# A change to a kernel

A Trainium2 kernel in raw Bass. Each change is traced through the code before it is run; then its result is given, and at the end why.

## The inputs

From the reference program:

~~~python
kernel_name = 'mk_pixart_resid_d1_seqx_r4_12a65c'
~~~

The reference program's inputs, by name, type and shape:

~~~text
x: float32 [16, 256, 512]
ctx_2048: float32 [16, 256, 512]
itok_B_779_1933: int32 [16]
L0_ffn_Wg: float32 [512, 8]
L0_ffn_w1: float32 [8, 512, 2048]
L0_ffn_w2: float32 [8, 2048, 512]
~~~

## The kernel

This version passes the check below. Parts that the changes do not touch are left out, as marked.

~~~python
from contextlib import ExitStack
import concourse.bass as bass
import numpy as np
from concourse import mybir
F32 = mybir.dt.float32
F32R = mybir.dt.float32r
I32 = mybir.dt.int32
U32 = mybir.dt.uint32
ALU = mybir.AluOpType
ACT = mybir.ActivationFunctionType
AX = mybir.AxisListType.X
P = 128
B, CH, D = 16, 256, 512
HEADS = 8
HD = CH // HEADS
HPG = P // HD
G = B * CH // P
S = B * CH
NC4 = D // P
E, TOPK, FF = 8, 2, 2048
CAP = -(-5 * S * TOPK // (4 * E))
T = 512
TB = T // P
NF = FF // P
ROW = 528
# ... lines 26 to 28 left out
STACK = 3 * HD
COPIES = 6
MROWS = 2 * HPG
PIECES = 16
NRAW = 3
# ... lines 34 to 40 stand in the diff
SLOTS = G
RING = 6
# ... lines 43 to 49 stand in the diff
    return s % 2 == 1 and 0 <= (s - 7) // 2 < B
def disp_tile(disp, n):
    return disp.rearrange("(e n p) w -> e n p w", e=E, p=P)[n // 2, TB * (n % 2):TB * (n % 2) + TB].rearrange(
        "n p w -> p n w")
def bank_turns():
    s_turn, t_turn = {}, {}
    for s in range(SLOTS):
        for c in range(NC4):
            for i in range(HPG):
                if live(s):
                    s_turn["s", s, c, i] = len(s_turn) + 1
                if live(s - 2):
                    t_turn["t", s - 2, c, i] = len(t_turn) + 1
                if i == 1 and c == 2 and live(s - 5):
                    t_turn["x2t", s - 5] = len(t_turn) + 1
                if i == 1 and c == 2 and live(s - 1):
                    t_turn["vt", s - 1] = len(t_turn) + 1
                if i == 1 and c == 3 and (live(s - 5) or pair_in(s)):
# ... lines 68 to 73 stand in the diff
                if i == 2:
                    if c == 0:
                        t_turn["x2t", g - 3] = len(t_turn) + 1
                    if c == 2 and g == G - 2:
# ... lines 78 to 94 stand in the diff
        def sem(name):
# ... lines 96 to 102 stand in the diff
        klen_i = sb("klen_i", [P, B], I32)
        klen_f = sb("klen_f", [P, B])
# ... lines 105 to 110 left out
        e_row0 = sb("e_row0", [P, E])
# ... lines 112 to 116 left out
        totals_f = sb("totals_f", [P, E])
# ... lines 118 to 122 left out
        probs = [sb(f"probs{i}", [P, HPG, D]) for i in range(3)]
        vt = [sb(f"vt{i}", [P, NC4, P]) for i in range(4)]
        qf = sb("qf", [P, D])
# ... lines 126 to 130 left out
        nmax = [sb(f"nmax{i}", [P, NC4, HPG]) for i in range(2)]
        nmax_hl = [sb(f"nmax_hl{i}", [P, NC4, HD]) for i in range(2)]
        nturn = [sb(f"nturn{i}", [P, NC4, HD]) for i in range(2)]
        o_sb = [sb(f"o_sb{i}", [P, D]) for i in range(2)]
# ... lines 135 to 144 left out
        x2t = sb("x2t", [P, D])
        lg = [sb(f"lg{i}", [P, 2, E]) for i in range(2)]
# ... lines 147 to 152 left out
        topi = sb("topi", [P, 2, 8], U32)
        hot = sb("hot", [P, 2, TOPK, E])
        picked = sb("picked", [P, 2, E])
        before = [sb(f"before{i}", [P, 2, E]) for i in range(2)]
# ... lines 157 to 163 left out
        ps_s = [stack.enter_context(nc.psum_tensor(f"ps_s{i}", [P, D], F32)) for i in range(3)]
        ps_t = [stack.enter_context(nc.psum_tensor(f"ps_t{i}", [P, D], F32)) for i in range(3)]
        ps_o = stack.enter_context(nc.psum_tensor("ps_o", [P, D], F32))
        ps_l = stack.enter_context(nc.psum_tensor("ps_l", [P, D], F32))
        klen_ld = sem("klen_ld"); wg_ld = sem("wg_ld")
        zeroed = sem("zeroed")
        pool_const = sem("pool_const")
        dve_const = sem("dve_const")
# ... lines 172 to 183 left out
        qhi_ready = sem("qhi_ready"); khi_ready = sem("khi_ready")
        qlo_ready = sem("qlo_ready"); klo_ready = sem("klo_ready")
# ... lines 186 to 192 stand in the diff
        stat2 = sem("stat2"); var2 = sem("var2"); veps2 = sem("veps2"); rstd2 = sem("rstd2")
        x2_ready = sem("x2_ready"); zeros_ready = sem("zeros_ready")
        lg_saved = sem("lg_saved")
        total_ready = sem("total_ready"); spare_ready = sem("spare_ready")
# ... lines 197 to 202 stand in the diff
            return g // ring + 1
        block = stack.enter_context(nc.Block())
        @block.sync
        def _(sp):
            def maxima_in(g):
                sp.wait_ge(nmax_turned, g + 1)
                for a in range(NC4):
                    for part in range(2):
                        first = HD * a + HPG * part
                        sp.dma_start(qst[g % KR][STACK + part:STACK + part + 1, :, :].bitcast(F32).rearrange(
                                     "o h (i a j) -> o h i a j", i=NC4, a=NC4)[:, :, :, a, :],
                                     nturn[g % 2][first:first + HPG, :, :]).then_inc(mrow_ld[g % KR], 16)
# ... lines 215 to 218 left out
            def rows_out(g):
                sp.wait_ge(x1_ready, g + 1)
                sp.dma_start(out_rows[g * P:g * P + P, :], x1[g % 2][:]).then_inc(x1_st[g % 2], 16)
            for s in range(-3, SLOTS):
                if live(s - 1):
                    maxima_in(s - 1)
                if live(s + 3):
# ... lines 226 to 229 left out
                    if g >= 4:
                        sp.wait_ge(t_done, t_turn["vt", g - 4])
# ... lines 232 to 270 left out
        def _(pool):
# ... lines 272 to 279 left out
            nc.gpsimd.affine_select(out=ident[:], in_=ident[:], compare_op=ALU.not_equal, fill=1.0, base=0,
                                    pattern=[[-1, P]], channel_multiplier=1).then_inc(pool_const, 1)
            nc.gpsimd.affine_select(out=earlier[:], in_=ones[:], compare_op=ALU.is_gt, fill=0.0, base=0,
                                    pattern=[[1, P]], channel_multiplier=-1).then_inc(pool_const, 1)
# ... lines 284 to 329 left out
            for s in range(-2, SLOTS):
                if s == 0:
# ... lines 332 to 334 left out
                    nc.gpsimd.affine_select(out=dims_hd, in_=dims_hd, compare_op=ALU.not_equal, fill=1.0, base=0,
                                            pattern=[[-1, HPG], [0, HD]], channel_multiplier=1).then_inc(dims_made, 1)
# ... lines 337 to 367 left out
                if live(s):
# ... lines 369 to 374 left out
                    nc.gpsimd.tensor_tensor(nmax_hl[s % 2][:, :, HPG:MROWS].bitcast(F32R), nmax[s % 2][:],
                                            nmax_hl[s % 2][:, :, 0:HPG], ALU.subtract).then_inc(nmax_ready, 1)
# ... lines 377 to 392 left out
        def _(act):
            disp_rows = disp.rearrange("(n p) w -> n p w", p=P)
            def keys_high(g):
# ... lines 396 to 398 left out
                nc.scalar.activation(khi[g % 2][:], ct[g % 4][:], ACT.Copy).then_inc(khi_ready, 1)
            def powers(g, c, i):
                n = NC4 * g + c
                k = t_turn["t", g, c, i]
# ... lines 403 to 416 stand in the diff
                if g >= 2:
                    act.wait_ge(x1_ready, g - 1)
                nc.scalar.activation(o_sb[g % 2][:], ps_o[:], ACT.Copy).then_inc(o_saved, 1)
            def row_turned(g):
                k = t_turn["x2t", g]
                act.wait_ge(t_done, k)
                if g == G - 5:
                    act.wait_ge(qlo_ready, G)
                elif g == G - 4:
# ... lines 426 to 432 stand in the diff
                if g < G - 1:
                    act.wait_ge(rt["pr"], n)
                nc.scalar.activation(lexp[:, h, :], lg[n % 2][:, h, :], ACT.Exp, bias=lmax[:, h:h + 1]
                                     ).then_inc(rt["lexp"], 1)
            for s in range(-2, SLOTS):
                for c in range(NC4):
                    if c == 0 and s < 0:
                        keys_high(s + 2)
                    if s == -2 and c == 0:
                        act.wait_ge(dve_const, 1)
                        nc.scalar.activation(sharp[:], klen_f[:], ACT.Ln).then_inc(sharp_ln, 1)
                    for i in range(HPG):
                        if live(s - 2):
                            powers(s - 2, c, i)
                        if i == 1 and c == 2 and live(s - 5):
                            g = s - 5
                            k = t_turn["x2t", g]
# ... lines 450 to 456 stand in the diff
                            g = s - 3
                            act.wait_ge(r_ready, g + 1)
                            if g >= 2:
                                act.wait_ge(s_done, s_turn["r", g - 2])
                            for part in range(2):
                                act.dma_start(r_rows[g % 2][HPG * part:HPG * part + HPG, :].bitcast(F32
# ... lines 463 to 472 left out
                    if c == 0 and live(s - 3):
# ... lines 474 to 477 left out
                        nc.scalar.activation(l_sb[g % 2][:], ps_l[:], ACT.Copy).then_inc(l_saved, 1)
                        act.wait_ge(l_saved, g + 1)
# ... lines 480 to 485 left out
                    if live(s + 2) and c == (1 if s < 0 else 3):
                        g = s + 2
                        act.wait_ge(q_ready, g + 1)
                        nc.scalar.activation(qhi[g % 2][:], qf[:], ACT.Copy).then_inc(qhi_ready, 1)
                if s == 0:
                    act.wait_ge(dims_made, 2)
                    for part in range(2):
                        act.dma_start(to_dims[HPG * part:HPG * part + HPG, :].bitcast(F32), dims[:]).then_inc(dims_st, 16)
                if 1 <= s <= FILLS // 2:
                    if s == 1:
                        act.wait_ge(dve_const, 4)
                    for n in (2 * s - 2, 2 * s - 1):
                        act.dma_start(disp_rows[n], fill[:]).then_inc(fill_st, 16)
            for g in (G - 2, G - 1):
                for c in range(NC4):
                    powers(g, c, 0)
                    powers(g, c, 1)
                    if c == 0:
                        sums_out(g - 1)
                        row_turned(g - 3)
                    if g == G - 2 and c == 2:
                        values(G - 1)
                    if g == G - 1 and c == 1:
                        row_turned(G - 3)
# ... lines 510 to 521 stand in the diff
        @block.vector
        def _(dve):
# ... lines 524 to 533 left out
            def q_scaled(g):
# ... lines 535 to 537 left out
                nc.vector.tensor_scalar(qf[:], xt[g % 4][:], st1[g % 2][:, 6:7], st1[g % 2][:, 10:11],
                                        ALU.subtract, ALU.mult).then_inc(q_ready, 1)
            def x_scaled(g):
                dve.wait_ge(rstd2, g + 1)
                if g >= RING:
                    dve.wait_ge(row_st[g % RING], turns(g - RING, RING) * (16 * TOPK))
                nc.vector.tensor_scalar(xrow[:, g % RING, 0:D], x1[g % 2][:], st2[g % 2][:, 6:7],
                                        st2[g % 2][:, 9:10], ALU.subtract, ALU.mult).then_inc(x2_ready, 1)
# ... lines 546 to 568 left out
            for s in range(-2, SLOTS):
                if s == -1:
# ... lines 571 to 573 left out
                    nc.vector.memset(fill[:], 0.0).then_inc(dve_const, 1)
                    dve.wait_ge(dve_const, 3)
                    nc.vector.memset(fill[:, IDCOL:IDCOL + 1].bitcast(I32), S).then_inc(dve_const, 1)
# ... lines 577 to 579 left out
                    nc.vector.tensor_copy(e_f[:], e_i[:]).then_inc(dve_const, 1)
                    dve.wait_ge(dve_const, 5)
                    nc.vector.tensor_scalar(e_row0[:], e_f[:], float(CAP), None, ALU.mult)
                    nc.vector.tensor_scalar(e_cap[:], e_f[:], float(CAP), float(CAP), ALU.mult, ALU.add)
                    nc.vector.memset(before[0][:, 0, :], 0.0).then_inc(dve_const, 1)
                    dve.wait_ge(dve_const, 6)
                    nc.vector.tensor_copy(before[0][0:1, 0, :], e_row0[0:1, :]).then_inc(rt["start"], 1)
                if s < 0:
                    q_stats(s + 2)
                    q_var(s + 2)
                    if s == -2:
                        dve.wait_ge(sharp_ln, 1)
                        nc.vector.tensor_scalar(sharp[:], sharp[:], SCALE, None, ALU.mult).then_inc(dve_const, 1)
                        dve.wait_ge(dve_const, 2)
                    q_scaled(s + 2)
                    continue
                for c in range(NC4):
                    for i in range(HPG):
                        if live(s):
                            k = s_turn["s", s, c, i]
# ... lines 600 to 606 stand in the diff
                            dve.wait_ge(lg_saved, s - 5)
                            if n >= 2:
                                dve.wait_ge(rt["lexp"], 2 * n - 2)
                            nc.vector.tensor_reduce(lmax[:], lg[(n - 1) % 2][:], AX, ALU.max, negate=True
# ... lines 611 to 630 left out
                        if (c, i) == (1, 0) and pair_in(s):
                            n = (s - 7) // 2 + 1
                            dve.wait_ge(rt["lexp"], 2 * n)
                            nc.vector.reduce_sum(zsum[:], lexp[:], AX).then_inc(rt["zsum"], 1)
# ... lines 635 to 662 left out
                        if (c, i) == (1, 2) and pair_in(s):
                            n = (s - 7) // 2 + 1
                            dve.wait_ge(rt["top"], n * 2)
                            for h in range(2):
                                nc.vector.max_index(topi[:, h, :], top[:, h, :], pr[:, h, :]).then_inc(rt["topi"], 1)
                        if (c, i) == (1, 3) and pair_in(s):
                            n = (s - 7) // 2 + 1
                            dve.wait_ge(rt["topi"], n * 2)
# ... lines 671 to 677 left out
                        if (c, i) == (2, 1) and pair_in(s):
# ... lines 679 to 685 left out
                            nc.vector.tensor_tensor(b[:, 1, :], b[:, 0, :], picked[:, 0, :], ALU.add
                                                    ).then_inc(rt["before"], 1)
                            dve.wait_ge(rt["before"], n)
# ... lines 689 to 691 left out
                            q_scaled(s + 2)
                        if (c, i) == (3, 1) and live(s - 5):
# ... lines 694 to 706 stand in the diff
                            nc.vector.scalar_tensor_tensor(place[:], over[:], float(1 << 20), pos, ALU.mult, ALU.add
                                                           ).then_inc(rt["place"], 1)
                        if (c, i) == (3, 1) and (live(s - 5) or pair_in(s)):
# ... lines 710 to 713 left out
                            dve.sem_inc(s_free, 1)
                        if (c, i) == (1, 1) and live(s - 4):
                            g = s - 4
# ... lines 717 to 729 stand in the diff
                nc.vector.reciprocal(l_sb[g % 2][:], ps_l[:]).then_inc(l_saved, 1)
            def weighed(g):
                if g == G - 4:
# ... lines 733 to 739 stand in the diff
                    dve.wait_ge(l_saved, g + 1)
# ... lines 741 to 746 stand in the diff
                    dve.wait_ge(o_scaled, g - (G - 4))
            def rows_added(g):
                dve.wait_ge(res_ld[g % 4], 16 * turns(g, 4))
                dve.wait_ge(x1_st[g % 2], 16 * turns(g - 2, 2))
                dve.wait_ge(x1_ready, g)
                nc.vector.tensor_tensor(x1[g % 2][:], o_sb[g % 2][:], xres[g % 4][:], ALU.add).then_inc(x1_ready, 1)
                dve.wait_ge(x1_ready, g + 1)
                nc.vector.bn_stats(st2[g % 2][:, 0:6], x1[g % 2][:]).then_inc(stat2, 1)
                dve.wait_ge(stat2, g + 1)
                nc.vector.bn_aggr(st2[g % 2][:, 6:8], st2[g % 2][:, 0:6]).then_inc(var2, 1)
            def logits_out(g):
                k = s_turn["logits", g]
                dve.wait_ge(s_done, k)
# ... lines 760 to 766 stand in the diff
                dve.wait_ge(rt["lexp"], done - (h1 - h0))
                nc.vector.tensor_reduce(lmax[:, h0:h1], lgs[:, h0:h1], AX, ALU.max, negate=True).then_inc(rt["lmax"], 1)
                for h in range(h0, h1):
                    nc.vector.max(top[:, h, :], lgs[:, h, :]).then_inc(rt["top"], 1)
# ... lines 771 to 777 stand in the diff
                                        ALU.is_equal).then_inc(rt["hot"], 1)
                dve.wait_ge(rt["hot"], n)
                nc.vector.tensor_tensor(picked[:, h0:h1], hot[:, h0:h1, 0, :], hot[:, h0:h1, 1, :], ALU.add
                                        ).then_inc(rt["picked"], 1)
                dve.wait_ge(rt["picked"], n)
            def counted_on(n):
                b, b_next = before[(n - 1) % 2], before[n % 2]
                dve.wait_ge(rt["counted"], n - 1)
                nc.vector.tensor_tensor(b[:, 1, :], b[:, 0, :], picked[:, 0, :], ALU.add).then_inc(rt["before"], 1)
                dve.wait_ge(rt["before"], n)
                nc.vector.tensor_tensor(b_next[:, 0, :], b[:, 1, :], picked[:, 1, :], ALU.add).then_inc(rt["counted"], 1)
            def gates_found(n, g, h0, h1):
                dve.wait_ge(rt["lexp"], 2 * min(n, B - 1) + max(n - B + 1, 0))
                nc.vector.reduce_sum(zsum[:, h0:h1], lexp[:, h0:h1], AX).then_inc(rt["zsum"], 1)
                dve.wait_ge(rt["zsum"], n)
                nc.vector.reciprocal(zinv[:, h0:h1], zsum[:, h0:h1]).then_inc(rt["zinv"], 1)
                dve.wait_ge(rt["zinv"], n)
                nc.vector.tensor_tensor(pr[:, h0:h1], lexp[:, h0:h1], bcast(zinv[:, h0:h1], [P, h1 - h0, E]), ALU.mult
                                        ).then_inc(rt["pr"], 1)
                nc.vector.tensor_scalar(xrow[:, g % RING:g % RING + h1 - h0, IDCOL].bitcast(I32),
                                        tok[:, g:g + h1 - h0], 1.0, None, ALU.mult)
                dve.wait_ge(rt["pr"], n)
                gates_out(g, h0, h1)
            def places_out(n, at, h0, h1):
# ... lines 802 to 808 stand in the diff
                nc.vector.scalar_tensor_tensor(place[:, h0:h1], over[:, h0:h1], float(1 << 20), pos, ALU.mult, ALU.add
                                               ).then_inc(rt["place"], 1)
                rows_found(n, h0, h1)
                dve.sem_inc(s_free, 1)
                rows_kept(n, at, h0, h1)
# ... lines 814 to 816 left out
            x_scaled(G - 5)
            maxima_turned(G - 1)
            reciprocal(G - 3)
            weighed(G - 4)
# ... lines 821 to 826 stand in the diff
            x_scaled(G - 4)
            gates_found(B - 2, G - 6, 0, 2)
            places_out(B - 2, (B - 3) % 2, 0, 2)
            x_scaled(G - 3)
            reciprocal(G - 2)
            weighed(G - 2)
            rows_added(G - 2)
# ... lines 834 to 863 stand in the diff
            nc.vector.tensor_tensor(spare_f[:], spare_0[:], bcast(totals_f[:], [P, E, FILLS]), ALU.add
# ... lines 865 to 869 left out
            nc.vector.scalar_tensor_tensor(spare_f[:], spare_over[:], float(1 << 20), spare_f[:], ALU.mult, ALU.add
                                           ).then_inc(spare_ready, 1)
            dve.wait_ge(spare_ready, 3)
            nc.vector.tensor_copy(spare[:], spare_f[:].rearrange("p e n -> p (e n)")).then_inc(spare_ready, 1)
            dve.wait_ge(spare_ready, 4)
# ... lines 875 to 887 stand in the diff
                if c == 0:
                    pe.wait_ge(t_free, t_turn["vt", g])
                    if g >= 1:
                        pe.wait_ge(o_saved, g)
                for h in range(HPG):
                    hd = slice(HD * h, HD * h + HD)
                    nc.tensor.matmul(ps_o[hd, :], vt[g % 4][:, c, hd], probs[n % 3][:, h, :],
                                     start=(c == 0), stop=(c == NC4 - 1))
                if c == 0 and g >= 1:
                    pe.wait_ge(l_saved, g)
                for h in range(HPG):
# ... lines 899 to 904 stand in the diff
                if c == 0 and i == 0:
# ... lines 906 to 908 left out
                bank = t_bank(t_turn["t", g, c, i])
                nc.tensor.matmul(bank[:], kst[g % KR][0:STACK + 2, i, cols],
                                 qst[g % KR][0:STACK + 2, i, :], start=True, stop=True).then_inc(t_done, 1)
            def row_turned(g):
                pe.wait_ge(x2_ready, g + 1)
                bank = t_bank(t_turn["x2t", g])
                for q in range(NC4):
                    done = nc.tensor.transpose(bank[:, P * q:P * q + P], xrow[:, g % RING, P * q:P * q + P], ident[:])
                done.then_inc(t_done, 1)
            def values(g):
                pe.wait_ge(c_ld[g % 4], 16 * turns(g, 4))
                bank = t_bank(t_turn["vt", g])
                for q in range(NC4):
                    done = nc.tensor.transpose(bank[:, P * q:P * q + P], ct[g % 4][:, P * q:P * q + P], ident[:])
                done.then_inc(t_done, 1)
            def shares(g):
# ... lines 925 to 927 left out
                bank = s_bank(s_turn["r", g])
                nc.tensor.matmul(bank[:], to_dims[:], r_rows[g % 2][:], start=True, stop=True).then_inc(s_done, 1)
            def logits(g):
                bank = s_bank(s_turn["logits", g])
                pe.wait_ge(t_free, t_turn["x2t", g])
                rows = x2t if g % 2 == 0 else qf
                for q in range(NC4):
                    done = nc.tensor.matmul(bank[:, 0:E], rows[:, P * q:P * q + P], wg_sb[:, q, :],
                                            start=(q == 0), stop=(q == NC4 - 1))
                done.then_inc(s_done, 1)
            def places(n, h0, h1):
                bank = s_bank(s_turn["places", n])
                pos = bank[:, 2 * E + E * h0:2 * E + E * h1]
                nc.tensor.matmul(pos, earlier[:], picked[:, h0:h1].rearrange("p h e -> p (h e)"), start=True, stop=False)
                nc.tensor.matmul(pos, ones[:], before[(min(n, B) - 1) % 2][:, h0:h1].rearrange("p h e -> p (h e)"),
                                 start=False, stop=True).then_inc(s_done, 1)
            pe.wait_ge(pool_const, 6)
            for s in range(SLOTS):
                for c in range(NC4):
                    for i in range(HPG):
                        cols = slice(P * i, P * i + P)
                        if live(s):
                            if c == 0 and i == 0:
                                pe.wait_ge(stack_ld[s % KR], turns(s, KR) * (16 * COPIES))
                            bank = s_bank(s_turn["s", s, c, i])
# ... lines 953 to 960 left out
                        if i == 1 and c == 3 and (live(s - 5) or pair_in(s)):
                            bank = s_bank(s_turn["lp", s])
                            if pair_in(s):
                                n = (s - 7) // 2 + 1
                                pe.wait_ge(rt["before"], n)
                                pos = bank[:, 2 * E:4 * E]
                                nc.tensor.matmul(pos, earlier[:], picked[:].rearrange("p h e -> p (h e)"),
                                                 start=True, stop=False)
                                done = nc.tensor.matmul(pos, ones[:], before[(n - 1) % 2][:].rearrange("p h e -> p (h e)"),
                                                        start=False, stop=True)
                            if live(s - 5):
                                pe.wait_ge(t_free, t_turn["x2t", s - 5])
                                if s == 5:
                                    pe.wait_ge(wg_ld, 16)
                                for q in range(NC4):
                                    done = nc.tensor.matmul(bank[:, 0:E], x2t[:, P * q:P * q + P], wg_sb[:, q, :],
                                                            start=(q == 0), stop=(q == NC4 - 1))
                            done.then_inc(s_done, 1)
                        if i == 1 and c == 1 and live(s - 4):
                            shares(s - 4)
                    if c == 0 and live(s - 3):
                        weighted(s - 3, NC4 - 1)
                    if c > 0 and live(s - 2):
# ... lines 984 to 990 stand in the diff
                    turned_logits(g, c, 0)
# ... lines 992 to 994 left out
                    weighted(g if c else g - 1, (c - 1) % NC4)
                    if c == 0:
                        row_turned(g - 3)
                    if g == G - 2:
# ... lines 999 to 1002 left out
                        if c == 3:
                            pe.wait_ge(rt["before"], B - 2)
                            places(B - 2, 0, 2)
                    else:
                        if c == 1:
                            logits(G - 4)
                            row_turned(G - 3)
# ... lines 1010 to 1038 stand in the diff
    out_rows = out.rearrange("b c l -> (b c) l")
    with ExitStack() as stack:
        totals = stack.enter_context(nc.sbuf_tensor("totals", [P, E], I32))
        fill = stack.enter_context(nc.sbuf_tensor("fill", [P, ROW], F32))
# ... lines 1043 to 1053 stand in the diff
        return w1[e].rearrange("(p c) f -> p c f", c=NC4)[:, :, 2 * P * j:2 * P * j + 2 * P]
    return w2[e].rearrange("(f p) d -> p f d", p=P)[:, 2 * j:2 * j + 2, :]
def raw_view(raw, i):
# ... lines 1057 to 1070 stand in the diff
        w2lo = sb("w2lo", [P, NF, D], F32R)
        xend = sb("xend", [P, 2 * TB, P])
# ... lines 1073 to 1086 left out
        y_part = sb("y_part", [P, D])
        ps_x = stack.enter_context(nc.psum_tensor("ps_x", [P, T], F32))
# ... lines 1089 to 1095 stand in the diff
        xend_tail_ld = sem("xend_tail_ld")
        w_hi = sem("w_hi")
# ... lines 1098 to 1198 left out
                weights(e + 1, range(12, PIECES))
        @block.gpsimd
# ... lines 1201 to 1210 stand in the diff
                        pool.wait_ge(first_ld[b], 16)
                    tail = xin[:, :, D:ROW]
# ... lines 1213 to 1354 left out
        def _(dve):
# ... lines 1356 to 1438 left out
            def y_out_end(e, j):
# ... lines 1440 to 1442 left out
                dve.wait_ge(ed_done, NC4 * (m + 1))
                nc.vector.tensor_copy(y_part[own, :], ps_y[j][other, :]).then_inc(ey_moved, 1)
                dve.wait_ge(ey_moved, m + 1)
                nc.vector.tensor_tensor(y_part[own, :], ps_y[j][own, :], y_part[own, :], ALU.add).then_inc(ey_summed, 1)
                dve.wait_ge(ey_summed, m + 1)
                dve.wait_ge(zeroed, 3)
                if j >= 2:
                    dve.wait_ge(ey_added[0], 16 * (e + 1))
                elif e >= 1:
                    dve.wait_ge(ey_added[0], 16 * e)
                    dve.wait_ge(ey_added[1], 16 * e)
                nc.vector.tensor_scalar(y_end[own, :], y_part[own, :], end_gates[e % 2][own, j // 2:j // 2 + 1], None,
                                        ALU.mult).then_inc(ey_ready, 1)
# ... lines 1456 to 1504 left out
            y_out(N - 1)
        @block.tensor
# ... lines 1507 to 1513 stand in the diff
                    done = nc.tensor.transpose(ps_y[c][:, P * b:P * b + P], xin[:, b, c:D:NC4], ident[:])
                    if b == TB - 1:
                        done.then_inc(x0_done, 1)
            def up(n, f):
                k = NF * n + f
                fs = slice(P * f, P * f + P)
# ... lines 1520 to 1526 left out
                for c in range(NC4):
# ... lines 1528 to 1531 left out
                    done = nc.tensor.matmul(to, w1lo[:, c, fs], xhi[n % 2][:, c, :], start=False, stop=(c == NC4 - 1))
                done.then_inc(h_done, 1)
            def down(n, f, blocks=range(TB)):
# ... lines 1535 to 1538 left out
                for b in blocks:
# ... lines 1540 to 1549 left out
                    done = nc.tensor.matmul(ps_y[b][:], hlo[k % 2][:, bs], w2hi[:, f, :], start=False, stop=(f == NF - 1))
                    if f == NF - 1:
                        done.then_inc(y_done, 1)
            def end_up(e, j, q, steps=range(2 * NC4)):
# ... lines 1554 to 1559 left out
                for step in steps:
                    c = step // 2
                    done = nc.tensor.matmul(end_bank(2 * e, q)[:], ex[:, j % 2, c, :, :], (w1hi, w1lo)[step % 2][:, c, D * q:D * q + D],
# ... lines 1563 to 1565 left out
            def end_over(e, j, q):
# ... lines 1567 to 1570 left out
                for i in range(NC4):
                    done = nc.tensor.transpose(ps_x[:, HP * i:HP * i + HP], hrow[q % 2][:, P * i:P * i + P],
                                               ident[0:HP, 0:HP])
                done.then_inc(et_done, 1)
            def end_down(e, j, q):
# ... lines 1576 to 1579 left out
                for step in range(2 * NC4):
                    i = step // 2
                    done = nc.tensor.matmul(ps_y[j][:], eh[q % 2][:, i, :, :], (w2hi, w2lo)[step % 2][:, NC4 * q + i, :],
# ... lines 1583 to 1633 left out
def kernel(**inputs):
# ... lines 1635 to 1643 left out
    disp = nc.dram_tensor("dispatched", (E * CAP, ROW), F32, kind="Internal").ap()
# ... lines 1645 to 1647 left out
~~~

## The check

Each version is built for the chip and then run in the instruction-level simulator with its race detector on. The run must end, and the outputs must be finite and agree with the reference within bounds. A version can fail by a data race, a semaphore race, a deadlock, NaN or inf, wrong values, a read of memory that it has not written, or a refusal by the build. The simulator fills memory that was never written with NaN and refuses most reads of bytes that still belong to an earlier tile.

## Change 1, to the kernel above

~~~diff
--- before.py
+++ after.py
@@ -34,7 +34,7 @@
 XAT = (2, 5, 8, 11)
 ENDAT = 13
 XIN_AT = 2
-WARM = 8
+WARM = 2
 HP = P // 2
 ENDS = (CAP - 2 * T) // HP
 Q = 32
@@ -43,7 +43,7 @@
 FILLS = CAP // P
 LW = 16
 KR = 5
-WARMS = (12, 1, 4, 12)
+WARMS = (2, 14, 1, 5, 24)
 def live(g):
     return 0 <= g < G
 def pair_in(s):
@@ -68,6 +68,7 @@
                     s_turn["lp", s] = len(s_turn) + 1
                 if i == 1 and c == 1 and live(s - 4):
                     s_turn["r", s - 4] = len(s_turn) + 1
+    main = len(s_turn), len(t_turn)
     for g in (G - 2, G - 1):
         for c in range(NC4):
             for i in range(HPG):
@@ -78,17 +79,16 @@
                         t_turn["vt", G - 1] = len(t_turn) + 1
                     if c == 1 and g == G - 1:
                         t_turn["x2t", G - 3] = len(t_turn) + 1
-                    if c == 3 and g == G - 1:
-                        t_turn["x2t", G - 2] = len(t_turn) + 1
                 t_turn["t", g, c, i] = len(t_turn) + 1
+    t_turn["x2t", G - 2] = len(t_turn) + 1
     t_turn["x2t", G - 1] = len(t_turn) + 1
     for key in (("r", G - 4), ("logits", G - 5), ("places", B - 2), ("logits", G - 4), ("logits", G - 3),
                 ("places", B - 1), ("logits", G - 2), ("places", B), ("logits", G - 1), ("places", B + 1), "total"):
         s_turn[key] = len(s_turn) + 1
-    return s_turn, t_turn
+    return s_turn, t_turn, main
 def attention_and_dispatch(nc, x_rows, ctx_rows, klen, wg, out_rows, disp, totals, fill, spare,
-                           w1, w2, raw, raw_ld, xin, first_ld):
-    s_turn, t_turn = bank_turns()
+                           w1, w2, raw, raw_ld, xin, first_ld, ident):
+    s_turn, t_turn, (s_main, t_main) = bank_turns()
     with ExitStack() as stack:
         def sb(name, shape, dt=F32):
             return stack.enter_context(nc.sbuf_tensor(name, shape, dt))
@@ -96,7 +96,6 @@
             return stack.enter_context(nc.semaphore(name))
         def sems(name, n):
             return [sem(f"{name}{i}") for i in range(n)]
-        ident = sb("ident", [P, P])
         ones = sb("ones", [P, P])
         earlier = sb("earlier", [P, P])
         wg_sb = sb("wg_sb", [P, NC4, E])
@@ -186,7 +185,7 @@
         s_done = sem("s_done"); s_free = sem("s_free")
         t_done = sem("t_done"); t_free = sem("t_free")
         nmax_done = sem("nmax_done"); nmax_hi = sem("nmax_hi"); nmax_ready = sem("nmax_ready"); nmax_turned = sem("nmax_turned")
-        pv_done = sem("pv_done"); o_scaled = sem("o_scaled"); o_saved = sem("o_saved"); l_saved = sem("l_saved")
+        pv_done = sem("pv_done"); l_done = sem("l_done"); o_scaled = sem("o_scaled"); o_saved = sem("o_saved"); l_saved = sem("l_saved")
         l_ld = sems("l_ld", 2); r_ld = sems("r_ld", 2)
         r_whole = sem("r_whole"); r_hi = sem("r_hi"); r_ready = sem("r_ready")
         dims_made = sem("dims_made"); dims_st = sem("dims_st"); x1_ready = sem("x1_ready")
@@ -197,6 +196,12 @@
         rt = {n: sem("rt_" + n) for n in (
             "lmax", "lexp", "zsum", "zinv", "pr", "top", "topi", "hot", "picked", "start", "before", "counted",
             "over", "place", "chosen", "rowf", "rowd", "rowi", "gate")}
+        def s_at(k):
+            return ps_s[(k - 1) % 3] if k <= s_main else ps_s[(k - s_main - 1) % 2]
+        def t_at(k):
+            return ps_t[(k - 1) % 3] if k <= t_main else (ps_t + ps_s[2:])[(k - t_main - 1) % 4]
+        def last_turn(bank, main):
+            return max(k for k in range(main - 2, main + 1) if (k - 1) % 3 == bank)
         def by_dim(rows, g):
             return rows[g * P:g * P + P, :].rearrange("(h d) l -> d h l", h=HPG)
         def turns(g, ring):
@@ -403,14 +408,14 @@
                 act.wait_ge(t_done, k)
                 if i == 0 and n >= 3:
                     act.wait_ge(pv_done, n - 2)
-                nc.scalar.activation(probs[n % 3][:, i, :], ps_t[(k - 1) % 3][:], ACT.Exp).then_inc(t_free, 1)
+                nc.scalar.activation(probs[n % 3][:, i, :], t_at(k)[:], ACT.Exp).then_inc(t_free, 1)
             def values(g):
                 k = t_turn["vt", g]
                 act.wait_ge(t_done, k)
                 if g >= 4:
                     act.wait_ge(pv_done, 4 * (g - 3))
                 nc.scalar.activation(vt[g % 4][:].rearrange("p c (h d) -> p c d h", h=HPG),
-                                     ps_t[(k - 1) % 3][:].rearrange("p (c d h) -> p c d h", c=NC4, h=HPG),
+                                     t_at(k)[:].rearrange("p (c d h) -> p c d h", c=NC4, h=HPG),
                                      ACT.Copy).then_inc(t_free, 1)
             def sums_out(g):
                 act.wait_ge(pv_done, 4 * (g + 1))
@@ -426,7 +431,7 @@
                     act.wait_ge(s_done, s_turn["lp", G - 1])
                 else:
                     act.wait_ge(s_done, s_turn["logits", g - 2])
-                nc.scalar.activation((x2t if g % 2 == 0 else qf)[:], ps_t[(k - 1) % 3][:], ACT.Copy).then_inc(t_free, 1)
+                nc.scalar.activation((x2t if g % 2 == 0 else qf)[:], t_at(k)[:], ACT.Copy).then_inc(t_free, 1)
             def exps(g):
                 n, h = g // 2, g % 2
                 act.wait_ge(rt["lmax"], (n + 1 if g < G - 2 else B + g - (G - 2)))
@@ -450,7 +455,7 @@
                             act.wait_ge(t_done, k)
                             if g >= 1:
                                 act.wait_ge(s_done, s_turn["lp", s - 1])
-                            nc.scalar.activation(x2t[:], ps_t[(k - 1) % 3][:], ACT.Copy).then_inc(t_free, 1)
+                            nc.scalar.activation(x2t[:], t_at(k)[:], ACT.Copy).then_inc(t_free, 1)
                         if i == 1 and c == 2 and live(s - 1):
                             values(s - 1)
                         if (c, i) == (3, 0) and live(s - 3):
@@ -510,12 +515,12 @@
                     if g == G - 1 and c == 3:
                         exps(G - 4)
                         exps(G - 3)
-                        row_turned(G - 2)
                     powers(g, c, 2)
                     powers(g, c, 3)
                     if g == G - 2 and c == 2:
                         exps(G - 6)
                         exps(G - 5)
+            row_turned(G - 2)
             exps(G - 2)
             row_turned(G - 1)
             exps(G - 1)
@@ -600,7 +605,7 @@
                             dve.wait_ge(s_done, k)
                             if c == 0 and i == 0 and s >= 2:
                                 dve.wait_ge(nmax_ready, s - 1)
-                            nc.vector.tensor_reduce(nmax[s % 2][:, i, c:c + 1], ps_s[(k - 1) % 3][:], AX, ALU.max,
+                            nc.vector.tensor_reduce(nmax[s % 2][:, i, c:c + 1], s_at(k)[:], AX, ALU.max,
                                                     negate=True).then_inc(s_free, 1)
                         if (c, i) == (0, 0) and pair_in(s):
                             n = (s - 7) // 2 + 1
@@ -694,13 +699,13 @@
                             g = s - 5
                             k = s_turn["lp", s]
                             dve.wait_ge(s_done, k)
-                            done = nc.vector.tensor_copy(lg[g // 2 % 2][:, g % 2, :], ps_s[(k - 1) % 3][:, 0:E])
+                            done = nc.vector.tensor_copy(lg[g // 2 % 2][:, g % 2, :], s_at(k)[:, 0:E])
                             done.then_inc(lg_saved, 1)
                         if (c, i) == (3, 1) and pair_in(s):
                             n = (s - 7) // 2 + 1
                             k = s_turn["lp", s]
                             dve.wait_ge(s_done, k)
-                            pos = ps_s[(k - 1) % 3][:, 2 * E:4 * E].rearrange("p (h e) -> p h e", h=2)
+                            pos = s_at(k)[:, 2 * E:4 * E].rearrange("p (h e) -> p h e", h=2)
                             nc.vector.tensor_tensor(over[:], pos, e_cap[:].unsqueeze(1).to_broadcast([P, 2, E]), ALU.is_ge
                                                     ).then_inc(rt["over"], 1)
                             dve.wait_ge(rt["over"], n)
@@ -717,13 +722,16 @@
                             k = s_turn["r", g]
                             dve.wait_ge(s_done, k)
                             dve.wait_ge(o_saved, g + 1)
-                            nc.vector.tensor_tensor(o_sb[g % 2][:], ps_s[(k - 1) % 3][:], o_sb[g % 2][:], ALU.mult
+                            nc.vector.tensor_tensor(o_sb[g % 2][:], s_at(k)[:], o_sb[g % 2][:], ALU.mult
                                                     ).then_inc(s_free, 1)
                         if (c, i) == (3, 3) and live(s):
                             dve.wait_ge(s_free, s_turn["s", s, 3, 3])
                             dve.sem_inc(nmax_done, 1)
             def reciprocal(g):
-                dve.wait_ge(pv_done, 4 * (g + 1))
+                if g < G - 1:
+                    dve.wait_ge(pv_done, 4 * (g + 1))
+                else:
+                    dve.wait_ge(l_done, 1)
                 dve.wait_ge(l_saved, g)
                 if g - 2 <= G - 4:
                     dve.wait_ge(l_ld[g % 2], 16 * turns(g - 2, 2))
@@ -733,7 +741,7 @@
                     k = s_turn["r", g]
                     dve.wait_ge(s_done, k)
                     dve.wait_ge(o_saved, g + 1)
-                    nc.vector.tensor_tensor(o_sb[g % 2][:], ps_s[(k - 1) % 3][:], o_sb[g % 2][:], ALU.mult
+                    nc.vector.tensor_tensor(o_sb[g % 2][:], s_at(k)[:], o_sb[g % 2][:], ALU.mult
                                             ).then_inc(s_free, 1)
                     dve.wait_ge(s_free, k)
                 else:
@@ -741,6 +749,7 @@
                     if g < G - 1:
                         dve.wait_ge(o_saved, g + 1)
                     else:
+                        dve.wait_ge(pv_done, 4 * G)
                         dve.wait_ge(x1_ready, g - 1)
                     nc.vector.tensor_tensor(o_sb[g % 2][:], (o_sb[g % 2] if g < G - 1 else ps_o)[:], l_sb[g % 2][:], ALU.mult
                                             ).then_inc(o_scaled, 1)
@@ -760,7 +769,7 @@
                 dve.wait_ge(s_free, k - 1)
                 if g % 2 == 0:
                     dve.wait_ge(rt["lexp"], g - 2)
-                nc.vector.tensor_copy(lg[g // 2 % 2][:, g % 2, :], ps_s[(k - 1) % 3][:, 0:E]).then_inc(s_free, 1)
+                nc.vector.tensor_copy(lg[g // 2 % 2][:, g % 2, :], s_at(k)[:, 0:E]).then_inc(s_free, 1)
                 dve.wait_ge(s_free, k)
             def experts_picked(n, lgs, h0, h1):
                 done = 2 * min(n, B - 1) + max(n - B + 1, 0)
@@ -771,7 +780,8 @@
                 dve.wait_ge(rt["top"], done)
                 for h in range(h0, h1):
                     nc.vector.max_index(topi[:, h, :], top[:, h, :], lgs[:, h, :]).then_inc(rt["topi"], 1)
-                dve.wait_ge(rt["topi"], done)
+            def experts_marked(n, h0, h1):
+                dve.wait_ge(rt["topi"], 2 * min(n, B - 1) + max(n - B + 1, 0))
                 nc.vector.tensor_tensor(hot[:, h0:h1],
                                         e_f[:].unsqueeze(1).unsqueeze(1).to_broadcast([P, h1 - h0, TOPK, E]),
                                         topi[:, h0:h1, 0:TOPK].unsqueeze(3).to_broadcast([P, h1 - h0, TOPK, E]),
@@ -802,7 +812,7 @@
                 k = s_turn["places", n]
                 dve.wait_ge(s_done, k)
                 dve.wait_ge(s_free, k - 1)
-                pos = ps_s[(k - 1) % 3][:, 2 * E:4 * E].rearrange("p (h e) -> p h e", h=2)[:, h0:h1]
+                pos = s_at(k)[:, 2 * E:4 * E].rearrange("p (h e) -> p h e", h=2)[:, h0:h1]
                 nc.vector.tensor_tensor(over[:, h0:h1], pos, e_cap[:].unsqueeze(1).to_broadcast([P, h1 - h0, E]), ALU.is_ge
                                         ).then_inc(rt["over"], 1)
                 dve.wait_ge(rt["over"], n)
@@ -821,6 +831,7 @@
             rows_added(G - 4)
             logits_out(G - 5)
             experts_picked(B - 2, lg[(B - 3) % 2], 0, 2)
+            experts_marked(B - 2, 0, 2)
             counted_on(B - 2)
             weighed(G - 3)
             rows_added(G - 3)
@@ -834,30 +845,33 @@
             logits_out(G - 4)
             logits_out(G - 3)
             experts_picked(B - 1, lg[(B - 2) % 2], 0, 2)
+            experts_marked(B - 1, 0, 2)
             counted_on(B - 1)
             x_scaled(G - 2)
             gates_found(B - 1, G - 4, 0, 2)
             places_out(B - 1, (B - 2) % 2, 0, 2)
+            reciprocal(G - 1)
+            weighed(G - 1)
+            rows_added(G - 1)
             logits_out(G - 2)
             experts_picked(B, lg[(B - 1) % 2], 0, 1)
+            x_scaled(G - 1)
+            experts_marked(B, 0, 1)
             last, final = before[(B - 1) % 2], before[B % 2]
             dve.wait_ge(rt["counted"], B - 1)
             nc.vector.tensor_tensor(last[:, 1, :], last[:, 0, :], picked[:, 0, :], ALU.add).then_inc(rt["before"], 1)
-            reciprocal(G - 1)
-            weighed(G - 1)
-            rows_added(G - 1)
+            gates_found(B, G - 2, 0, 1)
             places_out(B, (B - 1) % 2, 0, 1)
-            x_scaled(G - 1)
-            gates_found(B, G - 2, 0, 1)
             logits_out(G - 1)
             experts_picked(B + 1, lg[(B - 1) % 2], 1, 2)
+            experts_marked(B + 1, 1, 2)
             dve.wait_ge(rt["before"], B)
             nc.vector.tensor_tensor(final[:, 0, :], last[:, 1, :], picked[:, 1, :], ALU.add).then_inc(rt["counted"], 1)
             gates_found(B + 1, G - 1, 1, 2)
             places_out(B + 1, (B - 1) % 2, 1, 2)
             k = s_turn["total"]
             dve.wait_ge(s_done, k)
-            nc.vector.tensor_tensor(totals_f[:], ps_s[(k - 1) % 3][:, 0:E], e_row0[:], ALU.subtract
+            nc.vector.tensor_tensor(totals_f[:], s_at(k)[:, 0:E], e_row0[:], ALU.subtract
                                     ).then_inc(total_ready, 1)
             dve.wait_ge(total_ready, 1)
             nc.vector.tensor_copy(totals[:], totals_f[:])
@@ -875,13 +889,23 @@
         @block.tensor
         def _(pe):
             def s_bank(k):
-                if k > 3:
+                if k > s_main + 2:
+                    pe.wait_ge(s_free, k - 2)
+                elif k > s_main:
+                    pe.wait_ge(s_free, last_turn(k - s_main - 1, s_main))
+                elif k > 3:
                     pe.wait_ge(s_free, k - 3)
-                return ps_s[(k - 1) % 3]
+                return s_at(k)
             def t_bank(k):
-                if k > 3:
+                if k > t_main + 4:
+                    pe.wait_ge(t_free, k - 4)
+                elif k == t_main + 4:
+                    pe.wait_ge(s_free, last_turn(2, s_main))
+                elif k > t_main:
+                    pe.wait_ge(t_free, last_turn(k - t_main - 1, t_main))
+                elif k > 3:
                     pe.wait_ge(t_free, k - 3)
-                return ps_t[(k - 1) % 3]
+                return t_at(k)
             def weighted(g, c):
                 n = 4 * g + c
                 pe.wait_ge(t_free, t_turn["t", g, c, HPG - 1])
@@ -899,6 +923,18 @@
                     hd = slice(HD * h, HD * h + HD)
                     done = nc.tensor.matmul(ps_l[hd, :], ones[:, 0:HD], probs[n % 3][:, h, :],
                                             start=(c == 0), stop=(c == NC4 - 1))
+                done.then_inc(pv_done, 1)
+            def last_weighted():
+                pe.wait_ge(t_free, t_turn["t", G - 1, NC4 - 1, HPG - 1])
+                held = probs[(4 * G - 1) % 3]
+                for h in range(HPG):
+                    hd = slice(HD * h, HD * h + HD)
+                    done = nc.tensor.matmul(ps_l[hd, :], ones[:, 0:HD], held[:, h, :], start=False, stop=True)
+                done.then_inc(l_done, 1)
+                for h in range(HPG):
+                    hd = slice(HD * h, HD * h + HD)
+                    done = nc.tensor.matmul(ps_o[hd, :], vt[(G - 1) % 4][:, NC4 - 1, hd], held[:, h, :],
+                                            start=False, stop=True)
                 done.then_inc(pv_done, 1)
             def turned_logits(g, c, i):
                 cols = slice(P * c, P * c + P)
@@ -984,7 +1020,7 @@
                         weighted(s - 2, c - 1)
             def warm(n):
                 for _ in range(n):
-                    nc.tensor.matmul(ps_t[t_turn["x2t", G - 1] % 3][:, 0:P], fill[:, 0:P], fill[:, P:2 * P],
+                    nc.tensor.matmul(t_at(t_turn["x2t", G - 1] + 1)[:, 0:P], fill[:, 0:P], fill[:, P:2 * P],
                                      start=True, stop=True)
             for g in (G - 2, G - 1):
                 for c in range(NC4):
@@ -1010,29 +1046,30 @@
                         if c == 2:
                             logits(G - 3)
                         if c == 3:
-                            row_turned(G - 2)
+                            pe.wait_ge(rt["before"], B - 1)
+                            places(B - 1, 0, 2)
                     turned_logits(g, c, 2)
                     turned_logits(g, c, 3)
-            pe.wait_ge(rt["before"], B - 1)
-            places(B - 1, 0, 2)
+            last_weighted()
+            row_turned(G - 2)
+            pe.wait_ge(dve_const, 4)
+            warm(WARMS[0])
             logits(G - 2)
-            weighted(G - 1, NC4 - 1)
+            warm(WARMS[1])
+            row_turned(G - 1)
             pe.wait_ge(rt["counted"], B - 1)
             pe.wait_ge(rt["picked"], B)
             places(B, 0, 1)
-            pe.wait_ge(dve_const, 4)
-            warm(WARMS[0])
-            row_turned(G - 1)
-            warm(WARMS[1])
+            warm(WARMS[2])
             logits(G - 1)
-            warm(WARMS[2])
+            warm(WARMS[3])
             pe.wait_ge(rt["before"], B)
             pe.wait_ge(rt["picked"], B + 1)
             places(B + 1, 1, 2)
             pe.wait_ge(rt["counted"], B)
             bank = s_bank(s_turn["total"])
             nc.tensor.matmul(bank[:, 0:E], ones[:], before[B % 2][:, 0, :], start=True, stop=True).then_inc(s_done, 1)
-            warm(WARMS[3])
+            warm(WARMS[4])
 def layer(nc, x, ctx, klen, wg, w1, w2, out, disp):
     x_rows = x.rearrange("b c l -> (b c) l")
     ctx_rows = ctx.rearrange("b c l -> (b c) l")
@@ -1043,11 +1080,13 @@
         spare = stack.enter_context(nc.sbuf_tensor("spare", [P, E * FILLS], I32))
         raw = [stack.enter_context(nc.sbuf_tensor(f"raw{i}", [P, 2 * D], F32)) for i in range(NRAW)]
         raw_ld = [stack.enter_context(nc.semaphore(f"raw_ld{i}")) for i in range(NRAW)]
+        ident = stack.enter_context(nc.sbuf_tensor("ident", [P, P], F32))
         xin = stack.enter_context(nc.sbuf_tensor("xin", [P, TB, ROW], F32R))
         first_ld = [stack.enter_context(nc.semaphore(f"first_ld{b}")) for b in range(TB)]
         attention_and_dispatch(nc, x_rows, ctx_rows, klen, wg, out_rows, disp, totals, fill, spare, w1, w2, raw, raw_ld,
-                               xin, first_ld)
-        experts(nc, w1, w2, out_rows, disp, totals, fill, spare, raw, raw_ld, xin[:].bitcast(F32), first_ld)
+                               xin, first_ld, ident)
+        experts(nc, w1, w2, out_rows, disp, totals, fill, spare, raw, raw_ld, xin[:].bitcast(F32), first_ld,
+                ident)
 def weight_piece(w1, w2, e, i):
     j = i // 2
     if i % 2 == 0:
@@ -1057,14 +1096,13 @@
     if i % 2 == 0:
         return raw[i % NRAW][:].rearrange("p (c f) -> p c f", c=NC4)
     return raw[i % NRAW][:].rearrange("p (f d) -> p f d", f=2)
-def experts(nc, w1, w2, out_rows, disp, totals, fill, spare, raw, raw_ld, xin, first_ld):
+def experts(nc, w1, w2, out_rows, disp, totals, fill, spare, raw, raw_ld, xin, first_ld, ident):
     N = 2 * E
     with ExitStack() as stack:
         def sb(name, shape, dt=F32):
             return stack.enter_context(nc.sbuf_tensor(name, shape, dt))
         def sem(name):
             return stack.enter_context(nc.semaphore(name))
-        ident = sb("ident2", [P, P])
         w1hi = sb("w1hi", [P, NC4, FF], F32R)
         w1lo = sb("w1lo", [P, NC4, FF], F32R)
         w2hi = sb("w2hi", [P, NF, D], F32R)
@@ -1089,7 +1127,6 @@
         ps_h = [stack.enter_context(nc.psum_tensor(f"ps_h{i}", [P, T], F32)) for i in range(3)]
         ps_y = [stack.enter_context(nc.psum_tensor(f"ps_y{i}", [P, D], F32)) for i in range(TB)]
         zeroed = sem("zeroed2")
-        ident_ready = sem("ident_ready")
         xin_ld = sem("xin_ld")
         xend_ld = sem("xend_ld")
         xtail_ld = sem("xtail_ld")
@@ -1201,10 +1238,7 @@
         def _(pool):
             nc.gpsimd.memset(zeros[:], 0).then_inc(zeroed, 1)
             nc.gpsimd.memset(y_end[:], 0.0).then_inc(zeroed, 1)
-            nc.gpsimd.memset(ident[:], 0.0).then_inc(zeroed, 1)
-            pool.wait_ge(zeroed, 3)
-            nc.gpsimd.affine_select(out=ident[:], in_=ident[:], compare_op=ALU.not_equal, fill=1.0, base=0,
-                                    pattern=[[-1, P]], channel_multiplier=1).then_inc(ident_ready, 1)
+            pool.wait_ge(zeroed, 2)
             def keep_ids(n):
                 if n == 0:
                     for b in range(TB):
@@ -1507,7 +1541,6 @@
         def _(pe):
             for i in range(WARM):
                 nc.tensor.matmul(ps_h[i % 3][:, 0:P], fill[:, 0:P], fill[:, P:2 * P], start=True, stop=True)
-            pe.wait_ge(ident_ready, 1)
             def x_turn(b):
                 pe.wait_ge(first_ld[b], 16)
                 for c in range(NC4):
~~~

### Trace

1. The diff in order:
 - `WARM` goes from 8 to 2, and `WARMS` gets five entries.
 - `bank_turns` returns the main-loop counts and moves ("x2t", G-2) after the last "t" turn.
 - `ident` moves to `layer`.
 - `l_done` is new, and so are `s_at`, `t_at` and `last_turn`.
 - ACT reads through `t_at`, and `row_turned(G - 2)` moves after the powers loop.
 - DVE reads through `s_at`. `reciprocal(G-1)` waits `l_done`, and `weighed(G-1)` waits `pv_done`.
 - `experts_marked` is split from `experts_picked`, and the DVE tail is reordered.
 - PE has new `s_bank` and `t_bank` waits, `last_weighted`, and a reordered tail.
 - `experts` takes `ident`. It drops `ident2`, `ident_ready`, one memset that increments `zeroed`, the affine_select and the PE wait. The Pool wait becomes 2.

2. Turn counts with G = 32. In the main loop "s" gives 32*16 = 512, "lp" for s = 5..31 gives 27, and "r" for s = 4..31 gives 28, so `s_main` = 567. On the other side "t" gives 30*16 = 480, "x2t" 27 and "vt" 31, so `t_main` = 538. The tail of t has 32 "t" turns, x2t 27 and 28, vt 31, x2t 29, x2t 30 and x2t 31, which makes 38. The last turn is 576.

3. Does the score ring change from three banks to two safely? Turn 568 uses `ps_s[0]` and waits `last_turn(0, 567)` = 565, as 564 % 3 = 0. Turn 569 uses `ps_s[1]` and waits 566. Turn 570 uses `ps_s[0]` and waits 568. The total is turn 578 and waits 576. Each wait names the previous user of the same bank.

4. Does the turned ring enter `ps_s[2]` too early? Turn 539 uses `ps_t[0]` and waits 538, whose 537 % 3 = 0. Turn 540 uses `ps_t[1]` and waits 536. Turn 541 uses `ps_t[2]` and waits 537. Turn 542 is the first on `ps_s[2]` and waits `s_free` 567, the "s",31,3,3 reduction, which has 566 % 3 = 2. Turn 543 waits `t_free` 539, the same bank. No score turn above 567 uses index 2, so the handoff is ordered by the consumer's completion increments.

5. Could the warm matmuls strike a bank in use? `t_at(577)` has index 38 % 4 = 2, so `ps_t[2]`. Its last turn is 573, "t",31,3,2. `last_weighted` first waits `t_free` for turn 574, so ACT has finished with 573. Turns 575 and 576 use indices 0 and 1. `fill` is covered by `pe.wait_ge(dve_const, 4)` before the first of them. The Trainium skill's PSUM page describes collisions per bank and quadrant, and the banks here are distinct.

6. Do `l_done` and the split last weighting hold? The ones-matmul into `ps_l` increments `l_done` on its last instruction. `reciprocal(G-1)` waits 1 and reads `ps_l` while PE writes only `ps_o`. `weighed(G-1)` reads `ps_o` after `pv_done` 4*32 = 128: 127 increments from `weighted` and one from `last_weighted`. Both accumulations were started at c = 0 by `weighted`, and `start=False` continues them. This closes.

7. Is there a cycle in the reordered tail? PE at g = 31, c = 3 waits `before` 15. DVE raises it in `counted_on(B - 1)`, after `logits_out(G - 3)`, which needs PE's `logits(G - 3)` from c = 2. Before that DVE needs `o_saved` for g = 30, from ACT at c = 0 of g = 31. All of these precede the wait. Next DVE's `gates_found(B-1)` needs `exps(G - 3)`, which ACT issues at c = 3 after powers 0 and 1, and those need PE work already issued.

8. Further down the tail, DVE's `reciprocal(G-1)` needs only `last_weighted`. ACT's `row_turned(G-2)` then feeds PE's `logits(G-2)`. DVE does `experts_picked(B)`, then `x_scaled(G-1)`, which lets PE's `row_turned(G-1)` go. `experts_marked(B)` gives `picked` 16 for `places(B)`. ACT's `exps(G-2)` needs lmax, given before. No cycle appears. `gates_found(B)` now precedes `places_out(B)` and waits for that exp only.

9. Is moving `ident` sound? It is allocated in `layer`, outside both stacks, and Pool fills it in the attention block with an affine_select that increments `pool_const`. PE waits `pool_const` 6 there. In `experts` the same tensor is read as `ident[:]` and `ident[0:HP, 0:HP]`. No printed line of `experts` writes it after the removal. One `[P, P]` F32 tensor moves outward and `ident2` goes, so there is no growth to sum in experts.

10. What depended on the removed memset's increment? In `experts`, `zeroed = sem("zeroed2")`. Before the change it was raised three times, by `zeros`, `y_end` and `ident`, and Pool waited for 3. Now `nc.gpsimd.memset(zeros[:], 0).then_inc(zeroed, 1)` and `nc.gpsimd.memset(y_end[:], 0.0).then_inc(zeroed, 1)` raise it to 2, and Pool waits 2.

11. Is every other waiter lowered? `y_out_end(e, j)` on DVE has, between its sum and the write of `y_end`, the printed line `dve.wait_ge(zeroed, 3)`. The diff has no hunk over it. The name is that of the experts' semaphore, because `y_out_end` is a closure in `experts`. The only printed increments are the two memsets. Nothing on them repeats: they stand at the top of the Pool program, outside any loop.

12. Following the first call: `ed_done` lets the copy into `y_part` go, `ey_moved` and `ey_summed` advance, then DVE waits for `zeroed` >= 3 with the value at 2. `ey_ready` is never raised for this block, so its scaled rows never become ready. DVE is in order, so all later work on it stops. Lines 1213 to 1354 and others are left out; on the printed lines no third increment remains. The wait has no condition on e or j, so every call of `y_out_end` meets it.

13. Weighing: the bank handoffs, the new semaphore and the reordered tail close. The stranded threshold does not close, and it is no race, because the wait can never be met. The attention part should finish, and the expert part should then stop at the first end block on DVE. The forecast is a deadlock, and the residual doubt is an unprinted increment of `zeroed2`.

Verdict before the run: it deadlocks (chance of passing: 4 in 100).

### Result

The version deadlocked.

~~~text
DeadlockException: Deadlock detected!
simulate(): machine quiescent with 23 timeline(s) still parked — deadlock:
  core 0 I-11109: parked on SemWait { wait: SyncWait { sync_type: semaphore, id: 212, ant_name: Some("w_ready"), wait_mode: sem_ge_imm, wait_value: Some(33), wait_reg: None }, receive_overhead_ns: 0 }
  core 0 I-11603: parked on SemWait { wait: SyncWait { sync_type: semaphore, id: 246, ant_name: Some("ey_ready"), wait_mode: sem_ge_imm, wait_value: Some(6), wait_reg: None }, receive_overhead_ns: 8 }
  core 0 I-12664: parked on SemWait { wait: SyncWait { sync_type: semaphore, id: 221, ant_name: Some("h_done"), wait_mode: sem_ge_imm, wait_value: Some(51), wait_reg: None }, receive_overhead_ns: 8 }
[cut]
~~~

## Trying a fix

Steps 11 and 12 found this fault. `ey_ready` (6) is raised in the printed lines only behind `dve.wait_ge(zeroed, 3)`. Its 6, and the `w_ready` 33 and `h_done` 51 waits as followers, rest on left-out lines. The message is cut; the threshold must be 2.

~~~diff
--- before.py
+++ after.py
@@ -1480,5 +1480,5 @@
                 nc.vector.tensor_tensor(y_part[own, :], ps_y[j][own, :], y_part[own, :], ALU.add).then_inc(ey_summed, 1)
                 dve.wait_ge(ey_summed, m + 1)
-                dve.wait_ge(zeroed, 3)
+                dve.wait_ge(zeroed, 2)
                 if j >= 2:
                     dve.wait_ge(ey_added[0], 16 * (e + 1))
~~~

The two remaining memsets raise `zeroed` to 2, and a wait for 2 still counts both, so `y_end` is zeroed before DVE writes it. The patch adds no instruction and no space. The open risk is a second fault that the stop hid: a left-out wait for the third increment, or a slip in the expert part, which has not yet run to its end with the shared `ident`. The attention tail closed in the trace, so a pass is likely. Chance of passing: 88 in 100.

The patched version passed the check.

The run confirms the lowered wait in `y_out_end`, on the simulator only, as the patched version was not run on a chip. The patch cures the fault, adds no order and gives up nothing of the change. The printed lines show no other wait on `zeroed` for more than 2. The try's account of the waiters named in the message is a guess at left-out lines, marked as such.

## Why change 1 failed

The deciding rule comes from the code: a wait must have a threshold that its increments can reach. Before the change the memset of `ident2` supplied the third increment, so the same wait on DVE was met. A chip would hang too, since the Trainium skill's hang page lists unsatisfiable semaphore waits as a cause; not run there.

The trace in hindsight. The forecast was right. Steps 10 to 12 decided it.

Step 8 is false where it says `reciprocal(G-1)` "needs only `last_weighted`": it also waits `l_saved` 31, which DVE's own `reciprocal(G - 2)` raises. It is false again in "waits for that exp only": `gates_found(B)` also waits for `zsum`, `zinv` and `pr` at 16, all raised by DVE. Neither adds a cycle.

The turn counts 567, 538, 576 and 578, the bank indices and `pv_done` 128 recount correctly. Steps 12 and 13 rested on left-out lines for the place of the first call and for the absence of another increment. The pass does not count the increments in left-out lines. It does show that a wait for 2 is met, and it turned up no fault in the bank handoff or the reordered tail.

To carry over. When a change deletes an instruction that increments a shared semaphore, recount the increments and compare every remaining wait on that semaphore, on all engines and inside helper functions, not only the wait next to the deletion.
